# A change to a kernel

A Trainium2 kernel in raw Bass. Each change is traced through the code before it is run; then its result is given, and at the end why.

## The inputs

From the reference program:

~~~python
kernel_name = 'mk_prb_d4_jaxref_r8_2ae51d'
~~~

The reference program's inputs, by name, type and shape:

~~~text
L0_attn_x: float32 [16, 256, 128]
L0_attn_log_A: float32 [128, 64]
L0_attn_B_param: float32 [128, 64]
L0_attn_C_param: float32 [128, 64]
L0_attn_D_param: float32 [128]
L0_attn_log_dt: float32 [128]
L0_attn_ln_gamma: float32 [128]
L0_attn_ln_beta: float32 [128]
L0_attn_W_out: float32 [128, 128]
L0_attn_b_out: float32 [128]
L0_ffn_ln_scale: float32 [128]
L0_ffn_ln_bias: float32 [128]
L0_ffn_gate_w: float32 [8, 128]
L0_ffn_Wg: float32 [8, 128, 256]
L0_ffn_Wu: float32 [8, 128, 256]
L0_ffn_Wd: float32 [8, 256, 128]
L0_ffn_sWg: float32 [128, 256]
L0_ffn_sWu: float32 [128, 256]
L0_ffn_sWd: float32 [256, 128]
L1_attn_Wq: float32 [128, 128]
L1_attn_Wk: float32 [128, 128]
L1_attn_Wv: float32 [128, 128]
L1_attn_Wo: float32 [128, 128]
L1_attn_bo: float32 [128]
L1_ffn_w_gate: int32 [384, 128]
L1_ffn_w_up: int32 [384, 128]
L1_ffn_w_down: int32 [128, 384]
L2_attn_Wq: float32 [128, 128]
L2_attn_bq: float32 [128]
L2_attn_Wk: float32 [128, 128]
L2_attn_bk: float32 [128]
L2_attn_Wv: float32 [128, 128]
L2_attn_bv: float32 [128]
L2_attn_Wo: float32 [128, 128]
L2_attn_bo: float32 [128]
L2_ffn_w1_w: float32 [512, 128]
L2_ffn_w1_s: float32 [512]
L2_ffn_w2_w: float32 [512, 128]
L2_ffn_w2_s: float32 [512]
L2_ffn_h1_w: float32 [512, 512]
L2_ffn_h1_s: float32 [512]
L2_ffn_h2_w: float32 [512, 512]
L2_ffn_h2_s: float32 [512]
L2_ffn_w3_w: float32 [128, 512]
L2_ffn_w3_s: float32 [128]
L3_attn_Wq: float32 [128, 128]
L3_attn_Wk: float32 [128, 128]
L3_attn_Wv: float32 [128, 128]
L3_attn_Wo: float32 [128, 128]
L3_ffn_cn_w1: float32 [128, 128]
L3_ffn_cn_b1: float32 [128]
L3_ffn_cn_w2: float32 [128, 64]
L3_ffn_cn_b2: float32 [64]
L3_ffn_cn_w3: float32 [64, 32]
L3_ffn_cn_b3: float32 [32]
L3_ffn_cn_w4: float32 [32, 1]
L3_ffn_cn_b4: float32 [1]
L3_ffn_gc_w1: float32 [128, 64]
L3_ffn_gc_b1: float32 [64]
L3_ffn_gc_w2: float32 [64, 32]
L3_ffn_gc_b2: float32 [32]
L3_ffn_gc_w3: float32 [32, 1]
L3_ffn_gc_b3: float32 [1]
L3_ffn_adaptive_range: float32 [1]
~~~

## The kernel

This version passes the check below. Parts that the changes do not touch are left out, as marked.

~~~python
from contextlib import ExitStack
import concourse.bass as bass
from concourse import mybir
F32 = mybir.dt.float32
F16 = mybir.dt.float16
I32 = mybir.dt.int32
ALU = mybir.AluOpType
ACT = mybir.ActivationFunctionType
AX = mybir.AxisListType
P = 128
BATCH, SEQ, DM = 16, 256, 128
TILES = BATCH * SEQ // P
CHUNK = 512
NCH = BATCH * SEQ // CHUNK
TPC = CHUNK // P
NST = 64
NE = 8
INTER = 256
IT = INTER // P
HEADS, HD = 16, 8
# ... lines 21 to 24 left out
def sl(i, n):
    return bass.ds(i, n)
def spread(ap, dims):
    return bass.AP(tensor=ap.tensor, offset=ap.offset, ap=[list(ap.ap[0])] + dims)
class Program:
    def __init__(self, nc, ctx, dram, out):
        self.nc, self.ctx, self.dram, self.out = nc, ctx, dram, out
        self.stage_sems = ExitStack()
        self.used = []
    def sem(self, name):
        s = self.stage_sems.enter_context(self.nc.semaphore(name))
        self.used.append(s)
        return s
# ... lines 38 to 46 left out
    def sb(self, name, shape, dt=F32, ctx=None):
        return (ctx or self.ctx).enter_context(self.nc.sbuf_tensor(name, shape, dt))
def norm(k, tag, xh, xl):
# ... lines 50 to 52 left out
    hi_done, lo_done = k.sem(f"{tag}_hi"), k.sem(f"{tag}_lo")
    mv, std, rstd, z = k.mv, k.std, k.rstd, k.z8
    NB = 4
    with nc.Block() as block:
        @block.gpsimd
        def _(pool):
            k.clear_retired(pool)
        @block.vector
        def _(dve):
# ... lines 62 to 64 left out
            def low_part(c):
                dve.wait_ge(hi_done, c + 1)
                at = slice(c * CHUNK, (c + 1) * CHUNK)
                dve.tensor_tensor(xl[:, at], k.ps[:, c % NB, :], xh[:, at], ALU.subtract).then_inc(lo_done, 1)
# ... lines 69 to 78 left out
        def _(act):
            act.activation(std[:], mv[:, :, 1], ACT.Sqrt, bias=k.eps[:, 0:1]).then_inc(std_done, 1)
            for c in range(NCH):
                act.wait_ge(turned, 4 * c + 4)
                act.activation(xh[:, c * CHUNK:(c + 1) * CHUNK], k.ps[:, c % NB, :], ACT.Copy).then_inc(hi_done, 1)
        @block.tensor
        def _(pe):
            for t in range(TILES):
                if t % TPC == 0 and t >= NB * TPC:
                    pe.wait_ge(lo_done, t // TPC - NB + 1)
                pe.wait_ge(z_ready, t + 1)
                pe.transpose(k.ps[:, t // TPC % NB, t % TPC * P:t % TPC * P + P], z[:, t % 8, :], k.ident[:]).then_inc(turned, 1)
    k.free_retired()
KPAD = SEQ + P
XQ = 4
QT = TILES // XQ
PAIRS, N_EX = (NE + 1) * IT, NE + 1
CH = 8
STEPS = DM // CH
# ... lines 98 to 109 stand in the diff
    sb = lambda name, shape, dt=F32: k.sb(name, shape, dt, ctx=ctx)
    shared = sb("gate_up_then_toeplitz", [P, 2 * (NE + 1) * INTER])
    wg = {n: shared[:, m * (NE + 1) * INTER:(m + 1) * (NE + 1) * INTER] for m, n in enumerate("gu")}
    w_hi = {n: sb(f"w_hi_{n}", [P, (NE + 1) * INTER], F16) for n in "gu"}
    w_lo = {n: sb(f"w_lo_{n}", [P, (NE + 1) * INTER], F16) for n in "gu"}
    wd = sb("w_Wd", [P, (NE + 1) * IT * DM])
# ... lines 116 to 120 left out
    xh, xl = sb("ex_x_hi", [P, BATCH * SEQ], F16), sb("ex_x_lo", [P, BATCH * SEQ], F16)
# ... lines 122 to 125 left out
    before, ones16 = sb("tokens_ahead", [P, P], F16), sb("ones16", [P, SEQ], F16)
    no_row = sb("no_row", [P, ROW])
# ... lines 128 to 131 left out
    xg = powers_then_rows[:, 0:XR * TPC * ROW].rearrange("p (m b w) -> p m b w", m=XR, w=ROW)
    kn = sb("ssm_k", [P, 2, SEQ])
# ... lines 134 to 138 left out
    pr, first, second, tmp = (sb(f"gate_{n}", [P, TILES, NE]) for n in ("p", "first", "second", "tmp"))
    red, inv, top = sb("gate_red", [P, TILES]), sb("gate_inv", [P, TILES]), sb("gate_top", [P, 2, TILES])
    chosen = sb("gate_chosen", [P, TILES * NE], F16)
    weight = sb("gate_weight", [P, 2, TILES])
    slot_f, slot = sb("slot_f", [P, TILES]), sb("slot", [P, 2, TILES], U32)
    ends = sb("expert_ends", [P, 2, 4 + NE])
    map_f, expert_map = sb("expert_map_f", [1, BLOCKS]), sb("expert_map", [1, BLOCKS], I32)
    toe = shared[:, 0:2 * CH * SEQ].rearrange("p (m c t) -> p m c t", m=2, c=CH)
    yg = shared[:, 0:YR * 2 * CHUNK].rearrange("p (m k t c) -> p m k t c", m=YR, k=2, c=DM)
    ysb = sb("conv_ysb", [P, 2, 2, SEQ])
    yc = sb("conv_chunk", [P, 2, CHUNK])
    so_far = ysb[:].rearrange("p a b c -> p (a b c)")[:, 0:2 * 48 * NE].rearrange("p (m t e) -> p m t e", m=2, e=NE)
    scratch = yc[:].rearrange("p a b -> p (a b)")
    levels = scratch[:, 0:NE * TILES].rearrange("p (e j) -> p e j", e=NE)
# ... lines 153 to 168 stand in the diff
    v2_done, std2_done, s2_done = k.sem("second_v"), k.sem("second_s"), k.sem("second_r")
    ea_done, step = k.sem("ssm_pre"), k.sem("ssm_step")
    rate_mm, rate_copied, arg_ready, exp_done = k.sem("ssm_rate_mm"), k.sem("ssm_rate"), k.sem("ssm_arg"), k.sem("ssm_exp")
    factors_ready, k_mm, k_copied = k.sem("ssm_factors"), k.sem("ssm_mm"), k.sem("ssm_k_copied")
    k_stored, zero_set, rows_set = k.sem("ssm_stored"), k.sem("ssm_zeroed"), k.sem("stacked_rows_set")
    prepared, logits_done = k.sem("gate_prepared"), k.sem("gate_logits")
    raw_mm, raw_copied = k.sem("gate_raw"), [k.sem(f"gate_raw_copied{m}") for m in range(2)]
# ... lines 176 to 182 stand in the diff
    t_in = [k.sem(f"conv_toeplitz{m}") for m in range(2)]
    c_mm, y_copied, y_stored = k.sem("conv_mm"), k.sem("conv_y"), [k.sem(f"conv_stored{m}") for m in range(2)]
    yc_in, o_mm, o_added = [k.sem(f"out_in{m}") for m in range(2)], k.sem("out_mm"), k.sem("out_added")
    gate_mm, up_mm, sg_ready, h_ready = k.sem("ex_gate"), k.sem("ex_up"), k.sem("ex_silu"), k.sem("ex_h")
    down_mm, acc_done = k.sem("ex_down"), k.sem("ex_acc")
# ... lines 188 to 195 stand in the diff
    lg = k.ps[:, LOGITS, 0:TILES * NE].rearrange("p (t e) -> p t e", e=NE)
    lg_parts = k.ps[:, LOGITS, 0:TILES * NE].rearrange("p (g c t e) -> p g c t e", g=2, c=4, e=NE)
    pick_rows = k.ident[:].rearrange("p (c f) -> p c f", f=32)[:, :, 0:NE]
# ... lines 199 to 205 left out
    def blocks(q):
        return min(TPC, BLOCKS - q * TPC)
# ... lines 208 to 214 left out
    with nc.Block() as block:
        @block.sync
        def _(sp):
# ... lines 218 to 220 left out
            def everywhere(dst, src, sem):
                sp.dma_start(dst[:], bass.AP(tensor=src.tensor, offset=src.offset, ap=[[0, P], [1, DM]])).then_inc(sem, 16)
# ... lines 223 to 226 left out
            sp.dma_start(log_A[:], d["L0_attn_log_A"]).then_inc(rate_in, 16)
# ... lines 228 to 233 left out
            sp.dma_start(C[:], d["L0_attn_C_param"]).then_inc(ssm_in, 16)
            load_x(3)
# ... lines 236 to 255 stand in the diff
            sp.wait_ge(k_copied, 2)
            for j in range(4):
                dst = bass.AP(tensor=k.kpad.tensor, offset=j * KPAD, ap=[[KD, KD], [4 * KPAD, 2 * KD], [1, KD]])
                sp.dma_start(dst, kn[32 * j:32 * j + KD].rearrange("p h (c b) -> p (h c) b", b=KD)).then_inc(k_stored, 16)
# ... lines 260 to 272 left out
            def load_rows(q):
                if q >= XR:
                    sp.wait_ge(q_turned, q - XR + 1)
                    sp.wait_ge(ids_done, q - XR + 1)
                src = rows_in[q * CHUNK:q * CHUNK + blocks(q) * P, :].rearrange("(b p) w -> p b w", p=P)
                sp.dma_start(xg[:, q % XR, 0:blocks(q), :], src).then_inc(xg_in[q % XR], 16)
            toeplitz(0)
            toeplitz(1)
# ... lines 281 to 287 stand in the diff
                if late_step(q) is not None:
                    toeplitz(late_step(q) + 2)
                    store_y(late_step(q))
                c = out_chunk(q + 1)
                if c is not None:
                    if c == 0:
                        sp.wait_ge(map_ready, 1)
# ... lines 295 to 306 left out
                if q == 11:
                    sp.wait_ge(zero_set, 2)
                    zeros = k.zero16[:, 0:SEQ].unsqueeze(1).to_broadcast([P, BATCH, SEQ])
                    ones = ones16[0:HEADS].unsqueeze(1).to_broadcast([HEADS, BATCH, SEQ])
                    for stacks in k.stacked.values():
                        for dst in stacks:
                            sp.dma_start(dst[:, 3], zeros).then_inc(rows_set, 16)
# ... lines 314 to 321 stand in the diff
                for n in range(2):
                    at = n * TOKENS + c * CHUNK
                    sp.dma_start(yg[:, c % YR, n], rows_out[at:at + CHUNK, :].rearrange("(t p) c -> p t c", p=P)
                                 ).then_inc(yg_in[c % YR], 16)
# ... lines 326 to 329 left out
        def _(pool):
            pool.memset(k.ident[:], 0.0).then_inc(const, 1)
# ... lines 332 to 342 left out
            pool.iota(marks_i[:, 0:TILES], pattern=[[P, TILES]], base=0, channel_multiplier=0).then_inc(ids_set, 1)
            pool.iota(marks_i[:, TILES:TILES + BLOCKS], pattern=[[1, BLOCKS]], base=0,
                      channel_multiplier=0).then_inc(ids_set, 1)
            pool.memset(no_row[:], NO_ROW).then_inc(ids_set, 1)
            pool.iota(marks_i[:, TILES + BLOCKS:], pattern=[[P, TILES]], base=0, channel_multiplier=1).then_inc(ids_set, 1)
            pool.wait_ge(ids_set, 4)
            pool.tensor_copy(marks[:], marks_i[:, 0:TILES + BLOCKS]).then_inc(ids_set, 1)
            pool.tensor_copy(z[:, :, DM], marks_i[:, TILES + BLOCKS:]).then_inc(ids_set, 1)
# ... lines 351 to 357 left out
            pool.wait_ge(const, 10)
            pool.affine_select(out=before[:], in_=before[:], compare_op=ALU.is_ge, fill=0.0, base=-1,
# ... lines 360 to 392 stand in the diff
                act.wait_ge(turned, 4 * c + 4)
                act.activation(k.xT[:, c * CHUNK:(c + 1) * CHUNK], k.ps[:, OB[c % 2], :], ACT.Copy).then_inc(xT_ready, 1)
            def high_parts(m):
                act.wait_ge(gu_in[m], 32)
                for n in "gu":
                    act.activation(w_hi[n][:, PARTS[m]], wg[n][:, PARTS[m]], ACT.Copy).then_inc(w_hi_done, 1)
            act.wait_ge(rate_in, 32)
# ... lines 400 to 402 left out
            for q in range(XQ):
# ... lines 404 to 409 left out
                if q == 2:
                    act.wait_ge(rate_mm, 1)
                    act.activation(rate_T[:], rates, ACT.Copy).then_inc(rate_copied, 1)
            high_parts(0)
# ... lines 414 to 416 left out
            act.activation(raw[:, 0, :], k.ps[:, RAW[0], :], ACT.Copy).then_inc(raw_copied[0], 1)
            copy_turned(6)
# ... lines 419 to 424 stand in the diff
                act.wait_ge(gate_mm, n + 1)
# ... lines 426 to 439 stand in the diff
                act.wait_ge(up_mm, (NCH + max(q - 1, 0)) * IT)
# ... lines 441 to 451 stand in the diff
                if q + 1 < QUADS:
                    rows_high(q + 1)
                silu((NCH + q) * IT + 1, blocks(q) * P)
                if q:
                    copy_out(q - 1)
            copy_out(QUADS - 1)
        @block.tensor
        def _(pe):
# ... lines 460 to 466 left out
            def logits(c):
                pe.wait_ge(xT_ready, c + 1)
# ... lines 469 to 472 left out
            def turn_logits():
                for m in range(2):
                    pe.wait_ge(raw_copied[m], 1)
                    for t in range(TPC):
                        pe.matmul(lg_parts[:, m, :, t, :], raw[:, m, t * P:t * P + P], pick_rows, start=True, stop=True,
                                  skip_group_check=True)
                pe.matmul(lb, bias[:], gate[:], start=True, stop=True, skip_group_check=True).then_inc(logits_done, 1)
# ... lines 480 to 494 left out
            def kernel_sums():
                pe.wait_ge(factors_ready, 1)
                pe.wait_ge(chain, 2)
                for c in range(64):
                    j, c4 = c % 4, c // 4
                    for half in range(2):
                        at = slice(64 * half, 64 * half + 64)
                        pe.matmul(k.ps[32 * j:32 * j + KD, KB[half], c4 * KD:c4 * KD + KD], powers[at, 0, c, :],
                                  powers[at, 1, c, :], start=(c4 == 0), stop=False, skip_group_check=True)
                pe.wait_ge(zero_set, 2)
                pe.wait_ge(row_in, 16)
                for half in range(2):
                    for j in range(4):
                        o = k.ps[32 * j:32 * j + KD, KB[half], 0:SEQ].rearrange("p (c b) -> p c b", b=KD)[:, :, KD - 1]
                        row = (half * 4 + j) * KD
                        ins = pe.matmul(o, at_zero[:], d_row[:, row:row + KD], start=False, stop=True,
                                        skip_group_check=True)
                ins.then_inc(k_mm, 1)
            def ranks():
                pe.wait_ge(ident_made, 3)
                pe.wait_ge(chosen_set, 1)
                pe.wait_ge(k_copied, 2)
                pe.matmul(ahead, before[:], chosen[:], start=True, stop=True, skip_group_check=True)
                pe.matmul(totals, ones16[:, 0:P], chosen[:], start=True, stop=True, skip_group_check=True).then_inc(rank_mm, 1)
            def product(bank, n, it, c):
                at = slice(c * CHUNK, (c + 1) * CHUNK)
                own = slice(NE * INTER + it * P, NE * INTER + it * P + P)
                hi, lo = (part[n][:, own] for part in (w_hi, w_lo))
                pe.matmul(k.ps[:, bank, :], hi, xh[:, at], start=True, stop=False)
# ... lines 524 to 529 stand in the diff
                    if n >= 2:
                        pe.wait_ge(sg_ready, n - 1)
                    product(GB[n % 2], "g", it, c).then_inc(gate_mm, 1)
# ... lines 533 to 551 stand in the diff
            def convolve(s):
                m, bank = s % 2, conv_bank(s)
                if s == 0:
                    pe.wait_ge(u_ready, 2 * XQ)
                    pe.wait_ge(slots_ready, 2)
                pe.wait_ge(t_in[m], s // 2 * 16 + 16)
                if s >= 2:
                    pe.wait_ge(y_copied, s - 1 if s < EARLY else s)
                for c in range(CH):
                    g, j = c // 4, c % 4
                    o = k.ps[32 * j:32 * j + BATCH, bank, g * SEQ:g * SEQ + SEQ]
                    pe.matmul(o, u[0][:, :, s * CH + c], toe[:, m, c, :], start=True, stop=False, skip_group_check=True)
                    ins = pe.matmul(o[:, 0:P], u[1][:, :, s * CH + c], toe[:, m, c, P:SEQ], start=False, stop=True,
                                    skip_group_check=True)
                ins.then_inc(c_mm, 1)
            def project_out(c):
# ... lines 568 to 571 left out
                    pe.wait_ge(y_copied, STEPS)
                for t in range(TPC):
# ... lines 574 to 592 stand in the diff
                if q:
                    pe.wait_ge(q_lo, q)
                else:
                    pe.wait_ge(y_copied, EARLY)
                for b in range(blocks(q)):
                    ins = pe.transpose(k.ps[:, ROWS_B, b * P:b * P + P], xg[:, q % XR, b, 0:DM], k.ident[:])
                ins.then_inc(q_turned, 1)
            def quad(q, own, it):
                n = (NCH + q) * IT + it
                for name, bank, free, made in (("g", GB[n % 2], sg_ready, gate_mm), ("u", UB[n % 2], h_ready, up_mm)):
# ... lines 603 to 620 stand in the diff
                    turn_rows(q + 1)
                quad(q, own, 1)
                if q:
                    down(NCH + q - 1, last)
                if late_step(q) is not None:
                    convolve(late_step(q))
                if out_chunk(q) is not None:
                    if out_chunk(q) == 0:
                        pe.wait_ge(wout_in, 16)
# ... lines 630 to 635 stand in the diff
            def statistics(q):
                dve.wait_ge(x_in[q], 16)
# ... lines 638 to 642 left out
            def normalize(q):
# ... lines 644 to 646 left out
                for t in range(q * QT, q * QT + QT):
                    dve.tensor_scalar(zt(t), k.x[:, t, :], mv[:, t, 0:1], rstd[:, t:t + 1],
                                      ALU.subtract, ALU.mult).then_inc(z_ready, 1)
            def low_parts(m):
                for i, n in enumerate("gu"):
                    dve.wait_ge(w_hi_done, 2 * m + i + 1)
                    dve.tensor_tensor(w_lo[n][:, PARTS[m]], wg[n][:, PARTS[m]], w_hi[n][:, PARTS[m]],
                                      ALU.subtract).then_inc(w_lo_done, 1)
            n_chain = 0
            def link(ins):
                nonlocal n_chain
                n_chain += 1
                ins.then_inc(chain, 1)
                dve.wait_ge(chain, n_chain)
# ... lines 661 to 697 left out
            def kernel_factors():
                dve.wait_ge(exp_done, 1)
                dve.tensor_tensor(powers[:, 0], powers[:, 0], rate_T[:, 1, :].unsqueeze(2).to_broadcast([P, P // 2, KD]),
                                  ALU.mult).then_inc(factors_ready, 1)
            def gate_probabilities():
                dve.wait_ge(exped, 1)
                link(dve.tensor_reduce(red[:], pr[:], AX.X, ALU.add))
                link(dve.reciprocal(inv[:], red[:]))
                link(dve.tensor_tensor(pr[:], pr[:], rows(inv[:]), ALU.mult))
            def pick(out, values, highest):
                link(dve.tensor_reduce(highest, values[:], AX.X, ALU.max))
                link(dve.tensor_tensor(out[:], values[:], rows(highest), ALU.is_equal))
                link(dve.tensor_tensor(out[:], out[:], each(order[:]), ALU.mult))
                link(dve.tensor_reduce(red[:], out[:], AX.X, ALU.max))
                link(dve.tensor_tensor(out[:], out[:], rows(red[:]), ALU.is_equal))
            def pick_second():
                link(dve.scalar_tensor_tensor(out=tmp[:], in0=first[:], scalar=-2.0, in1=pr[:], op0=ALU.mult, op1=ALU.add))
                pick(second, tmp, top[:, 1, :])
                dve.tensor_tensor(chosen[:].rearrange("p (t e) -> p t e", e=NE), first[:], second[:],
                                  ALU.add).then_inc(chosen_set, 1)
            def gate_weights():
                link(dve.tensor_tensor(red[:], top[:, 0, :], top[:, 1, :], ALU.add))
# ... lines 720 to 725 stand in the diff
            def slots():
                dve.wait_ge(rank_mm, 1)
                link(dve.tensor_copy(so_far[:, 0, 16:48, :], totals.rearrange("p (t e) -> p t e", e=NE)))
                for i in range(5):
                    back = 1 << i
                    link(dve.tensor_tensor(so_far[:, (i + 1) % 2, 16:48, :], so_far[:, i % 2, 16:48, :],
                                           so_far[:, i % 2, 16 - back:48 - back, :], ALU.add))
                dve.wait_ge(ids_set, 5)
# ... lines 734 to 741 left out
                link(dve.scalar_tensor_tensor(out=pos, in0=each(ends[:, 1, 3:3 + NE]), scalar=float(P), in1=pos,
                                              op0=ALU.mult, op1=ALU.add))
                for n, own in enumerate((first, second)):
                    link(dve.tensor_tensor(tmp[:], own[:], pos, ALU.mult))
                    link(dve.tensor_reduce(slot_f[:], tmp[:], AX.X, ALU.add))
                    dve.tensor_copy(slot[:, n, :], slot_f[:]).then_inc(slots_ready, 1)
                    dve.wait_ge(slots_ready, n + 1)
            def map_blocks():
# ... lines 750 to 756 stand in the diff
                                             op0=ALU.mult, op1=ALU.mult).then_inc(scaled, 1)
                dve.wait_ge(scaled, q * QT + QT)
                at = slice(q * QT // 2, q * QT // 2 + QT // 2)
                for half in range(2):
                    dve.tensor_tensor(u[half][:, at, :], u[half][:, at, :],
                                      beta[:].unsqueeze(1).to_broadcast([P, QT // 2, DM]), ALU.add).then_inc(u_ready, 1)
            def gated(g, it, cols=CHUNK):
                n = g * IT + it
# ... lines 765 to 768 left out
                dve.tensor_tensor(h[:, g % 3, it, 0:cols], sg[:, n % 2, 0:cols], k.ps[:, UB[n % 2], 0:cols],
                                  ALU.mult).then_inc(h_ready, 1)
            def residual(c):
                at = slice(c * TPC, c * TPC + TPC)
                dve.tensor_tensor(k.x[:, at, :], k.x[:, at, :], z[:, at, 0:DM], ALU.add).then_inc(x_plus, 1)
                dve.wait_ge(x_plus, 2 * c + 1)
                dve.tensor_tensor(k.x[:, at, :], k.x[:, at, :], b_out[:].unsqueeze(1).to_broadcast([P, TPC, DM]),
                                  ALU.add).then_inc(x_plus, 1)
            def add(c):
                dve.wait_ge(down_mm, c + 1)
                dve.wait_ge(x_plus, 2 * c + 2)
                xc = k.x[:, c * TPC:c * TPC + TPC, :]
                dve.tensor_tensor(xc, xc, k.ps[:, OB[c % 2], :].rearrange("p (t c) -> p t c", c=P),
                                  ALU.add).then_inc(acc_done, 1)
            def copy_y(s):
                m = s % 2
                dve.wait_ge(c_mm, s + 1)
                if s >= 2:
                    dve.wait_ge(y_stored[m], s // 2 * 64)
                bank = k.ps[:, conv_bank(s), :]
                back = bass.AP(tensor=bank.tensor, offset=bank.offset + SEQ - 1,
                               ap=[list(bank.ap[0]), [SEQ, 2], [-1, SEQ]])
                dve.tensor_copy(ysb[:, m], back).then_inc(y_copied, 1)
            def add_out(c):
                dve.wait_ge(o_mm, c + 1)
                xc = k.x[:, c * TPC:c * TPC + TPC, :]
                dve.tensor_tensor(xc, xc, k.ps[:, CB[1], :].rearrange("p (t c) -> p t c", c=P),
                                  ALU.add).then_inc(o_added, 1)
# ... lines 797 to 851 stand in the diff
                gated(NCH + q, 0, blocks(q) * P)
                if q + 1 < QUADS:
                    rows_low(q + 1)
                gated(NCH + q, 1, blocks(q) * P)
                if late_step(q) is not None:
                    copy_y(late_step(q))
                if out_chunk(q) is not None:
# ... lines 859 to 871 left out
        self.hi = k.sb(f"{tag}_hi_sb", [P, HB, 2, CHUNK], F16, ctx=ctx)
        self.lo = k.sb(f"{tag}_lo_sb", [P, HB, 2, CHUNK], F16, ctx=ctx)
# ... lines 874 to 885 left out
def front(k, at, z_out, wq, wk, wv, aggregated):
    nc, tag = k.nc, at.tag
    aggr_done, std_done, rstd_done = k.sem(f"{tag}_aggr"), k.sem(f"{tag}_std"), k.sem(f"{tag}_rstd")
    z_ready, turned, xT_ready = k.sem(f"{tag}_z"), k.sem(f"{tag}_turned"), k.sem(f"{tag}_xT")
    qk_mm, v_mm = k.sem(f"{tag}_qk"), k.sem(f"{tag}_v")
    hi_done, lo_done, v_done = k.sem(f"{tag}_hi"), k.sem(f"{tag}_lo"), k.sem(f"{tag}_vd")
    T_B, Q_B, K_B, V_B = (0, 1), (2, 3), (4, 5), (6, 7)
    mv, std, rstd = k.mv, k.std, k.rstd
    hi, lo, stored = at.hi, at.lo, at.stored
    with nc.Block() as block:
# ... lines 896 to 898 left out
        def _(pool):
            k.clear_retired(pool)
        @block.tensor
        def _(pe):
            def project(c):
                xc = k.xT[:, c * CHUNK:(c + 1) * CHUNK]
# ... lines 905 to 925 left out
        def _(act):
# ... lines 927 to 945 left out
        def _(dve):
# ... lines 947 to 958 left out
            def low_parts(c):
                for n, bank in enumerate((Q_B[c % 2], K_B[c % 2])):
                    dve.wait_ge(hi_done, c * 2 + n + 1)
                    if c >= HB:
                        dve.wait_ge(stored[c % HB], c // HB * 64)
                    dve.tensor_tensor(lo[:, c % HB, n, :], k.ps[:, bank, :], hi[:, c % HB, n, :],
                                      ALU.subtract).then_inc(lo_done, 1)
# ... lines 966 to 979 left out
        def _(sp):
# ... lines 981 to 1000 left out
def attend(k, at, wo, bo):
    nc, tag = k.nc, at.tag
    scale = 1.0 / float(HD) ** 0.5
# ... lines 1004 to 1016 left out
    with ExitStack() as st, nc.Block() as block:
# ... lines 1018 to 1028 left out
        def steps(engine, step):
            def of(s):
# ... lines 1031 to 1039 left out
        def _(sp):
# ... lines 1041 to 1069 left out
        def _(pool):
# ... lines 1071 to 1094 left out
        def _(pe):
# ... lines 1096 to 1196 left out
        def _(act):
# ... lines 1198 to 1223 left out
        def _(dve):
# ... lines 1225 to 1281 left out
def ffn1(k):
# ... lines 1283 to 1286 left out
    with ExitStack() as st, nc.Block() as block:
# ... lines 1288 to 1302 left out
        def _(pool):
# ... lines 1304 to 1307 left out
            for n, name in enumerate(L2_SPLIT):
                hi, lo, full = flat(k.w_hi[name]), flat(k.w_lo[name]), flat(w[name])
# ... lines 1310 to 1313 left out
        def _(pe):
            pe.wait_ge(dequant, 3)
            def gated(c):
                i = c[0] * 2 + c[1]
                xc = k.xT[:, sl(i * CHUNK, CHUNK)]
# ... lines 1319 to 1334 left out
        def _(act):
# ... lines 1336 to 1343 left out
        def _(dve):
# ... lines 1345 to 1370 left out
def layer2_body(k, xh, xl):
# ... lines 1372 to 1381 left out
    scale = 1.0 / float(HD) ** 0.5
    MXS, TLS = 2, 10
    with ExitStack() as st, nc.Block() as block:
# ... lines 1385 to 1402 left out
        def _(pool):
# ... lines 1404 to 1407 left out
            for c in range(NCH):
                xc = k.x[:, c * TPC:c * TPC + TPC, :]
# ... lines 1410 to 1412 left out
        def _(pe):
# ... lines 1414 to 1417 left out
            with pe.Fori(0, NCH // 2) as pair:
                for i in (pair * 2, pair * 2 + 1):
# ... lines 1420 to 1424 left out
                    def from_x(bank, name, t):
                        hi, lo = (part[name][:, t * P:t * P + P] for part in (k.w_hi, k.w_lo))
                        return product(bank, hi, lo, xh[:, at], xl[:, at], True, True)
                    def hidden(name, h_hi, h_lo, t, kt):
                        hi, lo = (part[name][:, kt, t * P:t * P + P] for part in (k.w_hi, k.w_lo))
# ... lines 1430 to 1477 left out
        def _(act):
            act.sem_inc(g2_done, 4)
            act.wait_ge(prep, 2)
            with act.Fori(0, NCH // 2) as pair:
                for i in (pair * 2, pair * 2 + 1):
# ... lines 1483 to 1485 left out
                    def silu(t):
                        act.wait_ge(a_mm, i * 8 + 2 * t + 1)
                        act.wait_ge(h_ready, i * 4 + t + 1)
                        act.activation(sg[:, t % 2, :], k.ps[:, t % 2, :], ACT.Silu,
                                       scale=w["s1"][:, t:t + 1]).then_inc(sg_ready, 1)
# ... lines 1491 to 1512 left out
                    for t in range(KT2):
# ... lines 1514 to 1516 left out
                        act.activation(h2_hi[:, t, :], k.ps[:, t, :], ACT.Gelu,
                                       scale=w["hs1"][:, t:t + 1]).then_inc(hi2_done, 1)
# ... lines 1519 to 1523 left out
        def _(dve):
# ... lines 1525 to 1530 left out
            with dve.Fori(0, NCH // 2) as pair:
                for i in (pair * 2, pair * 2 + 1):
                    n = 0
                    def link(ins):
                        nonlocal n
                        n += 1
                        ins.then_inc(tail_step, 1)
                        dve.wait_ge(tail_step, i * TLS + n)
# ... lines 1539 to 1568 left out
                    for j in range(WIN):
                        ins = dve.tensor_tensor(e[:, j], bank(W_B[j]), mx[:], ALU.subtract)
# ... lines 1571 to 1614 left out
    for part, name in ((k.w_hi, "hi"), (k.w_lo, "lo")):
        for n in L2_SPLIT:
            part[n] = k.sb(f"w_{name}_{n}", list(k.w[n].shape), F16, ctx=c)
def layer2(k):
    with ExitStack() as c:
        xh, xl = k.sb("f2_x_hi", [P, BATCH * SEQ], F16, ctx=c), k.sb("f2_x_lo", [P, BATCH * SEQ], F16, ctx=c)
# ... lines 1621 to 1623 left out
def global_net(k, beta):
    nc, w = k.nc, k.w
    v, a, m = k.sem("g_dve"), k.sem("g_act"), k.sem("g_pe")
    with ExitStack() as st, nc.Block() as block:
# ... lines 1628 to 1631 left out
        def _(dve):
# ... lines 1633 to 1646 left out
        def _(pe):
# ... lines 1648 to 1654 left out
        def _(act):
# ... lines 1656 to 1664 left out
GT = GC * TPC
def coupling(k, beta, z):
# ... lines 1667 to 1675 left out
    HT = GT // 2
    LAST = CYCLES - 1
    with ExitStack() as st, nc.Block() as block:
# ... lines 1679 to 1689 left out
        def _(pe):
# ... lines 1691 to 1718 left out
            def half(g, y, other, other_y):
# ... lines 1720 to 1734 left out
        def _(act):
# ... lines 1736 to 1753 left out
            def half(g, y, other, other_y):
# ... lines 1755 to 1769 left out
        def _(dve):
# ... lines 1771 to 1778 left out
            def twisted(g, y, h):
                at, own = slice(g * GT + h * HT, g * GT + h * HT + HT), slice(h * HT, h * HT + HT)
# ... lines 1781 to 1797 left out
        def _(pool):
# ... lines 1799 to 1803 left out
        def _(sp):
# ... lines 1805 to 1846 left out
        at = Heads(k, "at1", a)
# ... lines 1848 to 1854 left out
        k.ps = ctx.enter_context(nc.psum_tensor("banks", [P, 8, 512], F32))
        k.x = k.sb("x_res", [P, TILES, DM])
        k.xT = k.sb("xnT", [P, BATCH * SEQ])
        k.ident, k.ident16 = k.sb("ident", [P, P]), k.sb("ident16", [P, P], F16)
# ... lines 1859 to 1867 left out
        k.w, k.loads, k.w_hi, k.w_lo = {}, [], {}, {}
        def weight(c, name, shape, src, dt=F32):
# ... lines 1870 to 1937 left out
~~~

## The check

Each version is built for the chip and then run in the instruction-level simulator with its race detector on. The run must end, and the outputs must be finite and agree with the reference within bounds. A version can fail by a data race, a semaphore race, a deadlock, NaN or inf, wrong values, a read of memory that it has not written, or a refusal by the build. The simulator fills memory that was never written with NaN and refuses most reads of bytes that still belong to an earlier tile. The race detector takes semaphore waits and drains, with what follows from them, as order. Queue order serves between TensorE's matmuls and transposes, except in the row-tile case below; on another engine it does not order a compute instruction's write after an earlier compute instruction's read, whatever the distance. It also counts as data races, when nothing orders them, two engines on one PSUM bank and 32-partition quadrant, reads included; two matmuls from different row tiles of one tiling mode into one bank and quadrant; and two Pool instructions in which different Q7 cores both read or both write the same 16 partitions, the cores being counted from each operand's start partition. A wait on an engine's compute instruction covers its earlier compute instructions. Most reads of SBUF or PSUM bytes last written under another tensor's name are refused, padding included.

## Change 1, to the kernel above

~~~diff
--- before.py
+++ after.py
@@ -98,12 +98,13 @@
 KD = 16
 U32 = mybir.dt.uint32
 TOKENS = BATCH * SEQ
-ROW = DM + 1
+ROW = DM + 2
 BLOCKS = (2 * TOKENS + NE * (P - 1)) // P
 QUADS = -(-BLOCKS // TPC)
 NO_ROW = 2.0 * TOKENS
 EARLY = 12
 XR, YR = 3, 4
+AHEAD = 6
 def layer0(k, ctx):
     nc, d = k.nc, k.dram
     k.late0 = [late for layer, late in k.late.items() if 0 < layer < UPTO]
@@ -153,16 +154,16 @@
     pos = scratch[:, NE * TILES:2 * NE * TILES].rearrange("p (t e) -> p t e", e=NE)
     passed = scratch[0:1, 0:BLOCKS * NE].rearrange("p (b e) -> p b e", e=NE)
     sg, h = sb("ex_sg", [P, 2, CHUNK]), sb("ex_h_sb", [P, 3, IT, CHUNK])
+    ids, row_weight = sb("rows_back_to", [P, YR, TPC], U32), sb("rows_weight", [P, YR, TPC])
     xqh, xql = (xh[:, m * 2 * CHUNK:(m + 1) * 2 * CHUNK].rearrange("p (m t) -> p m t", m=2) for m in range(2))
-    ysc = xl[:].bitcast(F32)[:, 0:2 * CHUNK].rearrange("p (m b c) -> p m b c", m=2, c=DM)
-    ids = sb("rows_back_to", [P, XR, TPC], U32)
+    ysc = xl[:].bitcast(F32).rearrange("p (m b c) -> p m b c", m=YR, c=DM)
     st, mv, std, rstd = k.st, k.mv, k.std, k.rstd
     rows_in = nc.dram_tensor("expert_rows", (BLOCKS * P, ROW), F32).ap()
     rows_out = nc.dram_tensor("expert_outs", (2 * TOKENS, DM), F32).ap()
     x_in = [k.sem(f"x_arrived{q}") for q in range(XQ)]
     ssm_in, gate_in, ln_in = k.sem("ssm_weights_in"), k.sem("gate_weights_in"), k.sem("ln_weights_in")
     gu_in = [k.sem(f"gate_up_in{m}") for m in range(2)]
-    wd_in, wout_in, rate_in, row_in = k.sem("down_in"), k.sem("w_out_in"), k.sem("ssm_rate_in"), k.sem("ssm_row_in")
+    wds_in, wd_in, wout_in, rate_in, row_in = k.sem("shared_down_in"), k.sem("down_in"), k.sem("w_out_in"), k.sem("ssm_rate_in"), k.sem("ssm_row_in")
     const, ident_made, ids_set = k.sem("constants"), k.sem("ident_made"), k.sem("token_ids")
     stats_done, aggr_done, std_done = k.sem("n0_stats"), k.sem("n0_aggr"), k.sem("n0_std")
     rstd_done, z_ready, turned, xT_ready = k.sem("n0_rstd"), k.sem("n0_z"), k.sem("n0_turned"), k.sem("n0_xT")
@@ -176,7 +177,7 @@
     chain, exped, chosen_set, rank_mm = k.sem("gate_chain"), k.sem("gate_exp"), k.sem("gate_chosen"), k.sem("gate_ranks")
     slots_ready, map_ready = k.sem("slots_ready"), k.sem("map_ready")
     rows_blank, id_moved = k.sem("rows_blank"), k.sem("id_moved")
-    rows_sent = k.ctx.enter_context(nc.semaphore("rows_sent"))
+    rows_sent = [k.ctx.enter_context(nc.semaphore(f"rows_sent{m}")) for m in range(2)]
     x_plus, w_hi_done, w_lo_done = k.sem("x_plus"), k.sem("w_hi"), k.sem("w_lo")
     hi_done, lo_done = k.sem("ex_xh"), k.sem("ex_xl")
     scaled, u_ready = k.sem("conv_scaled"), k.sem("conv_u")
@@ -188,8 +189,8 @@
     xg_in, q_turned = [k.sem(f"rows_in{m}") for m in range(XR)], k.sem("rows_turned")
     q_hi, q_lo, ids_done = k.sem("rows_hi_done"), k.sem("rows_lo_done"), k.sem("rows_ids")
     out_copied = k.sem("expert_out_copied")
-    out_sent = [k.ctx.enter_context(nc.semaphore(f"expert_out_sent{m}")) for m in range(2)]
-    yg_in, combined, halved = [k.sem(f"outs_in{m}") for m in range(YR)], k.sem("combined"), k.sem("combined_first")
+    out_sent = [k.ctx.enter_context(nc.semaphore(f"expert_out_sent{m}")) for m in range(YR)]
+    yg_in, sum_mm, combined = [k.sem(f"outs_in{m}") for m in range(YR)], k.sem("outs_summed"), k.sem("combined")
     GB, UB, OB, CB = (0, 1), (2, 3), (4, 5), (6, 7)
     LOGITS, RATES, KB, RAW, ROWS_B = 4, 3, (7, 6), (6, 7), 6
     PARTS = (slice(NE * INTER, N_EX * INTER), slice(0, NE * INTER))
@@ -236,20 +237,20 @@
             for n in "gu":
                 sp.dma_start(wg[n][:, PARTS[0]], d["L0_ffn_sW" + n]).then_inc(gu_in[0], 16)
             sp.dma_start(wd[:, NE * IT * DM:].rearrange("p (t d) -> p t d", t=IT),
-                         d["L0_ffn_sWd"].rearrange("(t p) d -> p t d", p=P)).then_inc(wd_in, 16)
+                         d["L0_ffn_sWd"].rearrange("(t p) d -> p t d", p=P)).then_inc(wds_in, 16)
             sp.dma_start(d_row[:], d["D_row"].rearrange("(a p) -> a p", a=1)).then_inc(row_in, 16)
             everywhere(gamma, d["L0_attn_ln_gamma"], ln_in)
             everywhere(beta, d["L0_attn_ln_beta"], ln_in)
             everywhere(b_out, d["L0_attn_b_out"], ln_in)
-            sp.wait_ge(ids_set, 3)
-            sp.dma_start(rows_in.rearrange("(n p) w -> p n w", p=P),
-                         no_row[:].unsqueeze(1).to_broadcast([P, BLOCKS, ROW])).then_inc(rows_blank, 16)
             for n in "gu":
                 sp.dma_start(wg[n][:, PARTS[1]].rearrange("p (e i) -> p e i", i=INTER),
                              d["L0_ffn_W" + n].rearrange("e p i -> p e i")).then_inc(gu_in[1], 16)
             for e in range(NE):
                 sp.dma_start(wd[:, e * IT * DM:(e + 1) * IT * DM].rearrange("p (t d) -> p t d", t=IT),
                              d["L0_ffn_Wd"][e].rearrange("(t p) d -> p t d", p=P)).then_inc(wd_in, 16)
+            sp.wait_ge(ids_set, 3)
+            sp.dma_start(rows_in.rearrange("(n p) w -> p n w", p=P),
+                         no_row[:].unsqueeze(1).to_broadcast([P, BLOCKS, ROW])).then_inc(rows_blank, 16)
             sp.dma_start(w_out[:], d["W_outT"]).then_inc(wout_in, 16)
             sp.wait_ge(zero_set, 1)
             sp.dma_start(k.kpad[:, SEQ:KPAD], zero[:]).then_inc(k_stored, 16)
@@ -281,7 +282,8 @@
             for s in range(EARLY):
                 toeplitz(s + 2)
                 store_y(s)
-            sp.wait_ge(rows_sent, 2 * TILES * 16)
+            for m in range(2):
+                sp.wait_ge(rows_sent[m], TILES * 16)
             for q in range(XR):
                 load_rows(q)
             for q in range(QUADS):
@@ -314,8 +316,8 @@
                     sp.wait_ge(rows_set, 64)
                     for _, ks in k.stacked.values():
                         sp.dma_start(ks[0:P:HD, 3], ones).then_inc(rows_set, 16)
-            for m in range(2):
-                sp.wait_ge(out_sent[m], sum(blocks(q) for q in range(m, QUADS, 2)) * 16)
+            for m in range(YR):
+                sp.wait_ge(out_sent[m], sum(blocks(q) for q in range(m, QUADS, YR)) * 16)
             for c in range(NCH):
                 if c >= YR:
                     sp.wait_ge(combined, c - YR + 1)
@@ -360,33 +362,28 @@
                                pattern=[[1, P]], channel_multiplier=-1).then_inc(ident_made, 1)
             pool.affine_select(out=k.mask_qk[:], in_=k.mask_qk[:], compare_op=ALU.is_ge, fill=MASKED,
                                base=0, pattern=[[0, 4], [-1, P]], channel_multiplier=1)
-            def split_x(c):
-                at = slice(c * CHUNK, (c + 1) * CHUNK)
-                pool.wait_ge(xT_ready, c + 1)
-                pool.tensor_copy(xh[:, at], k.xT[:, at]).then_inc(hi_done, 1)
-                pool.wait_ge(hi_done, c + 1)
-                pool.tensor_tensor(xl[:, at], k.xT[:, at], xh[:, at], ALU.subtract).then_inc(lo_done, 1)
-            for c in range(NCH):
-                split_x(c)
             pool.wait_ge(ids_set, 6)
             pool.wait_ge(z_ready, TILES)
             pool.wait_ge(rows_blank, 16)
             for n in range(2):
                 pool.wait_ge(slots_ready, n + 1)
-                if n:
-                    pool.wait_ge(rows_sent, TILES * 16)
-                    pool.tensor_scalar(z[:, :, DM], z[:, :, DM], float(TOKENS), None, ALU.add).then_inc(id_moved, 1)
-                    pool.wait_ge(id_moved, 1)
-                for t in range(TILES):
-                    pool.indirect_dma_start(rows_in, bass.IndirectOffsetOnAxis(ap=slot[:, n, t:t + 1], axis=0),
-                                            z[:, t, :], None).then_inc(rows_sent, 16)
+                for m in range(2):
+                    at = slice(m * TILES // 2, (m + 1) * TILES // 2)
+                    if n:
+                        pool.wait_ge(rows_sent[m], TILES // 2 * 16)
+                        pool.tensor_scalar(z[:, at, DM], z[:, at, DM], float(TOKENS), None, ALU.add).then_inc(id_moved, 1)
+                        pool.tensor_copy(z[:, at, DM + 1], weight[:, 1, at]).then_inc(id_moved, 1)
+                        pool.wait_ge(id_moved, 2 * m + 2)
+                    for t in range(m * TILES // 2, (m + 1) * TILES // 2):
+                        pool.indirect_dma_start(rows_in, bass.IndirectOffsetOnAxis(ap=slot[:, n, t:t + 1], axis=0),
+                                                z[:, t, :], None).then_inc(rows_sent[m], 16)
             for q in range(QUADS):
                 pool.wait_ge(ids_done, q + 1)
                 pool.wait_ge(out_copied, q + 1)
                 for b in range(blocks(q)):
-                    pool.indirect_dma_start(rows_out, bass.IndirectOffsetOnAxis(ap=ids[:, q % XR, b:b + 1], axis=0),
-                                            ysc[:, q % 2, b, :], None, bounds_check=2 * TOKENS - 1,
-                                            oob_is_err=False).then_inc(out_sent[q % 2], 16)
+                    pool.indirect_dma_start(rows_out, bass.IndirectOffsetOnAxis(ap=ids[:, q % YR, b:b + 1], axis=0),
+                                            ysc[:, q % YR, b, :], None, bounds_check=2 * TOKENS - 1,
+                                            oob_is_err=False).then_inc(out_sent[q % YR], 16)
         @block.scalar
         def _(act):
             def copy_turned(c):
@@ -419,6 +416,9 @@
             copy_turned(7)
             act.wait_ge(arg_ready, 2)
             act.activation(powers, powers, ACT.Exp).then_inc(exp_done, 1)
+            for c in range(NCH):
+                at = slice(c * CHUNK, (c + 1) * CHUNK)
+                act.activation(xh[:, at], k.xT[:, at], ACT.Copy).then_inc(hi_done, 1)
             act.wait_ge(chain, 4)
             act.activation(pr[:], pr[:], ACT.Exp).then_inc(exped, 1)
             def silu(n, cols=CHUNK):
@@ -426,14 +426,12 @@
                 if n >= 2:
                     act.wait_ge(h_ready, n - 1)
                 act.activation(sg[:, n % 2, 0:cols], k.ps[:, GB[n % 2], 0:cols], ACT.Silu).then_inc(sg_ready, 1)
+            act.wait_ge(k_mm, 1)
+            for half in range(2):
+                act.activation(kn[:, half, :], k.ps[:, KB[half], 0:SEQ], ACT.Copy).then_inc(k_copied, 1)
+            high_parts(1)
             for n in range(NCH * IT):
                 silu(n)
-                if n == 5:
-                    act.wait_ge(k_mm, 1)
-                    for half in range(2):
-                        act.activation(kn[:, half, :], k.ps[:, KB[half], 0:SEQ], ACT.Copy).then_inc(k_copied, 1)
-                if n == 7:
-                    high_parts(1)
             def rows_high(q):
                 cols = blocks(q) * P
                 act.wait_ge(q_turned, q + 1)
@@ -441,11 +439,12 @@
                 act.activation(xqh[:, q % 2, 0:cols], k.ps[:, ROWS_B, 0:cols], ACT.Copy).then_inc(q_hi, 1)
             def copy_out(q):
                 act.wait_ge(down_mm, NCH + q + 1)
-                if q >= 2:
-                    act.wait_ge(out_sent[q % 2], q // 2 * TPC * 16)
-                act.activation(ysc[:, q % 2, 0:blocks(q), :],
-                               k.ps[:, OB[q % 2], 0:blocks(q) * P].rearrange("p (b c) -> p b c", c=DM),
-                               ACT.Copy).then_inc(out_copied, 1)
+                if q >= YR:
+                    act.wait_ge(out_sent[q % YR], q // YR * TPC * 16)
+                for b in range(blocks(q)):
+                    ins = act.activation(ysc[:, q % YR, b, :], k.ps[:, OB[q % 2], b * P:b * P + P], ACT.Copy,
+                                         scale=row_weight[:, q % YR, b:b + 1])
+                ins.then_inc(out_copied, 1)
             rows_high(0)
             for q in range(QUADS):
                 silu((NCH + q) * IT, blocks(q) * P)
@@ -524,6 +523,7 @@
                 pe.matmul(k.ps[:, bank, :], hi, xl[:, at], start=False, stop=False)
                 return pe.matmul(k.ps[:, bank, :], lo, xh[:, at], start=False, stop=True)
             def gate_up(c):
+                pe.wait_ge(hi_done, c + 1)
                 pe.wait_ge(lo_done, c + 1)
                 for it in range(IT):
                     n = c * IT + it
@@ -533,19 +533,15 @@
                     if n >= 2:
                         pe.wait_ge(h_ready, n - 1)
                     product(UB[n % 2], "u", it, c).then_inc(up_mm, 1)
-                    if n == 0:
-                        turn_logits()
             def down(g, own=None):
                 if g >= NCH + 2:
                     pe.wait_ge(out_copied, g - NCH - 1)
                 elif g >= 2:
                     pe.wait_ge(acc_done, g - 1)
-                else:
-                    pe.wait_ge(chain, 2)
                 pe.wait_ge(h_ready, (g + 1) * IT)
                 for t in range(TPC if own is None else len(own)):
                     for it in range(IT):
-                        at = (NE if own is None else own[t]) * (IT * DM) + it * DM
+                        at = (NE * INTER if own is None else own[t]) + it * DM
                         ins = pe.matmul(k.ps[:, OB[g % 2], t * P:t * P + P], h[:, g % 3, it, t * P:t * P + P],
                                         wd[:, sl(at, DM)], start=(it == 0), stop=(it == IT - 1), skip_group_check=True)
                 ins.then_inc(down_mm, 1)
@@ -574,19 +570,20 @@
                     ins = pe.matmul(k.ps[:, CB[1], t * P:t * P + P], yc[:, c % 2, t * P:t * P + P], w_out[:],
                                     start=True, stop=True)
                 ins.then_inc(o_mm, 1)
+            turn_logits()
+            kernel_sums()
+            ranks()
             pe.wait_ge(w_lo_done, 2)
             for c in range(NCH):
                 gate_up(c)
                 if c == 1:
-                    pe.wait_ge(wd_in, 16 * N_EX)
-                if c == 2:
-                    kernel_sums()
-                if c == 3:
-                    ranks()
+                    pe.wait_ge(wds_in, 16)
                 if c:
                     down(c - 1)
+                if c >= 2:
+                    convolve(c - 2)
             down(NCH - 1)
-            for s in range(EARLY):
+            for s in range(NCH - 2, EARLY):
                 convolve(s)
             def turn_rows(q):
                 pe.wait_ge(xg_in[q % XR], q // XR * 16 + 16)
@@ -603,18 +600,24 @@
                     pe.wait_ge(free, n - 1)
                     for b, e in enumerate(own):
                         o, x_hi, x_lo = k.ps[:, bank, b * P:b * P + P], xqh[:, q % 2, b * P:b * P + P], xql[:, q % 2, b * P:b * P + P]
-                        hi, lo = (part[name][:, sl(e * INTER + it * P, P)] for part in (w_hi, w_lo))
+                        hi, lo = (part[name][:, sl(e + it * P, P)] for part in (w_hi, w_lo))
                         pe.matmul(o, hi, x_hi, start=True, stop=False, skip_group_check=True)
                         pe.matmul(o, hi, x_lo, start=False, stop=False, skip_group_check=True)
                         ins = pe.matmul(o, lo, x_hi, start=False, stop=True, skip_group_check=True)
                     ins.then_inc(made, 1)
             pe.wait_ge(map_ready, 1)
             pe.wait_ge(w_lo_done, 4)
-            turn_rows(0)
+            pe.wait_ge(wd_in, 16 * NE)
             last = None
             for q in range(QUADS):
-                own = [pe.value_load(expert_map[0:1, q * TPC + b:q * TPC + b + 1], min_val=0, max_val=NE)
-                       for b in range(blocks(q))]
+                if q % AHEAD == 0:
+                    _, first_columns = nc.values_load_multi_w_load_instructions(
+                        expert_map[0:1, q * TPC:min((q + AHEAD) * TPC, BLOCKS)], engines=(mybir.EngineType.PE,),
+                        min_val=0, max_val=NE * INTER,
+                        skip_runtime_bounds_check_because="a count of at most NE ends, times INTER")
+                own = first_columns[q % AHEAD * TPC:q % AHEAD * TPC + blocks(q)]
+                if q == 0:
+                    turn_rows(0)
                 pe.wait_ge(q_lo, q + 1)
                 quad(q, own, 0)
                 if q + 1 < QUADS:
@@ -630,6 +633,14 @@
                     project_out(out_chunk(q))
                 last = own
             down(NCH + QUADS - 1, last)
+            for c in range(NCH):
+                pe.wait_ge(yg_in[c % YR], c // YR * 32 + 32)
+                if c >= YR:
+                    pe.wait_ge(combined, c - YR + 1)
+                for n in range(2):
+                    ins = pe.matmul(k.ps[:, c % YR, :], k.ident[:], yg[:, c % YR, n].rearrange("p t c -> p (t c)"),
+                                    start=(n == 0), stop=(n == 1))
+                ins.then_inc(sum_mm, 1)
         @block.vector
         def _(dve):
             dve.memset(k.ps[:], 0.0)
@@ -720,6 +731,8 @@
                 link(dve.tensor_scalar(red[:], red[:], EPS, None, ALU.add))
                 link(dve.reciprocal(inv[:], red[:]))
                 link(dve.tensor_tensor(weight[:], top[:], inv[:].unsqueeze(1).to_broadcast([P, 2, TILES]), ALU.mult))
+                dve.wait_ge(ids_set, 6)
+                link(dve.tensor_copy(z[:, :, DM + 1], weight[:, 0, :]))
             def clear_sums():
                 link(dve.memset(so_far[:, :, 0:16, :], 0.0))
                 link(dve.memset(ends[:], 0.0))
@@ -750,7 +763,7 @@
                 link(dve.tensor_tensor(passed, block_of[0:1].unsqueeze(2).to_broadcast([1, BLOCKS, NE]),
                                        ends[0:1, 1, 4:].unsqueeze(1).to_broadcast([1, BLOCKS, NE]), ALU.is_ge))
                 link(dve.tensor_reduce(map_f[:], passed, AX.X, ALU.add))
-                dve.tensor_copy(expert_map[:], map_f[:]).then_inc(map_ready, 1)
+                dve.tensor_scalar(expert_map[:], map_f[:], float(INTER), None, ALU.mult).then_inc(map_ready, 1)
             def second_norm(q):
                 for t in range(q * QT, q * QT + QT):
                     dve.scalar_tensor_tensor(out=u[t % 2][:, t // 2, :], in0=zt(t), scalar=s2[:, t:t + 1], in1=gamma[:],
@@ -797,55 +810,55 @@
             def rows_low(q):
                 cols = blocks(q) * P
                 dve.wait_ge(q_hi, q + 1)
-                if q >= XR:
-                    dve.wait_ge(out_sent[(q - XR) % 2], ((q - XR) // 2 + 1) * TPC * 16)
+                if q >= YR:
+                    dve.wait_ge(out_sent[q % YR], q // YR * TPC * 16)
                 dve.tensor_tensor(xql[:, q % 2, 0:cols], k.ps[:, ROWS_B, 0:cols], xqh[:, q % 2, 0:cols],
                                   ALU.subtract).then_inc(q_lo, 1)
-                dve.tensor_copy(ids[:, q % XR, 0:blocks(q)], xg[:, q % XR, 0:blocks(q), DM]).then_inc(ids_done, 1)
+                dve.tensor_copy(row_weight[:, q % YR, 0:blocks(q)], xg[:, q % XR, 0:blocks(q), DM + 1])
+                dve.tensor_copy(ids[:, q % YR, 0:blocks(q)], xg[:, q % XR, 0:blocks(q), DM]).then_inc(ids_done, 1)
             def combine(c):
-                at = slice(c * TPC, c * TPC + TPC)
-                dve.wait_ge(yg_in[c % YR], c // YR * 32 + 32)
-                for n in range(2):
-                    for t in range(TPC):
-                        T = c * TPC + t
-                        ins = dve.scalar_tensor_tensor(out=k.x[:, T, :], in0=yg[:, c % YR, n, t, :],
-                                                       scalar=weight[:, n, T:T + 1], in1=k.x[:, T, :],
-                                                       op0=ALU.mult, op1=ALU.add)
-                    if n == 0:
-                        ins.then_inc(halved, 1)
-                        dve.wait_ge(halved, c + 1)
-                ins.then_inc(combined, 1)
+                xc = k.x[:, c * TPC:c * TPC + TPC, :]
+                dve.wait_ge(sum_mm, c + 1)
+                dve.tensor_tensor(xc, xc, k.ps[:, c % YR, :].rearrange("p (t c) -> p t c", c=P), ALU.add).then_inc(combined, 1)
                 dve.wait_ge(combined, c + 1)
                 for t in range(c * TPC, c * TPC + TPC):
                     dve.bn_stats(st[:, t, :], k.x[:, t, :]).then_inc(stats_done, 1)
                 dve.wait_ge(stats_done, TILES + c * TPC + TPC)
                 for t in range(c * TPC, c * TPC + TPC):
                     dve.bn_aggr(mv[:, t, :], st[:, t, :])
+            def low_part(c):
+                at = slice(c * CHUNK, (c + 1) * CHUNK)
+                dve.wait_ge(hi_done, c + 1)
+                dve.tensor_tensor(xl[:, at], k.xT[:, at], xh[:, at], ALU.subtract).then_inc(lo_done, 1)
+            kernel_factors()
+            clear_sums()
+            gate_probabilities()
+            pick(first, pr, top[:, 0, :])
+            pick_second()
+            gate_weights()
+            slots()
+            low_part(0)
+            low_parts(1)
             dve.wait_ge(ln_in, 48)
-            clear_sums()
+            second_norm(0)
+            low_part(1)
             for c in range(NCH):
                 for it in range(IT):
                     gated(c, it)
-                if c == 0:
-                    kernel_factors()
-                    gate_probabilities()
-                    pick(first, pr, top[:, 0, :])
-                if c == 1:
-                    pick_second()
-                    gate_weights()
+                if c + 1 < XQ:
+                    second_norm(c + 1)
+                if c + 2 < NCH:
+                    low_part(c + 2)
                 if c == 3:
-                    slots()
-                    low_parts(1)
-                if c == 4:
                     map_blocks()
-                if 4 <= c < 4 + XQ:
-                    second_norm(c - 4)
                 residual(c)
                 if c:
                     add(c - 1)
+                if c >= 3:
+                    copy_y(c - 3)
             add(NCH - 1)
             dve.wait_ge(acc_done, NCH)
-            for s in range(EARLY):
+            for s in range(NCH - 3, EARLY):
                 copy_y(s)
             rows_low(0)
             for q in range(QUADS):
~~~

### Trace

1. The hunks in order.
- ROW becomes 130, and AHEAD = 6.
- `ids` and the new `row_weight` have YR = 4 slots; `ysc` covers all of `xl`.
- `wds_in`, two `rows_sent`, four `out_sent` and `sum_mm` appear; `halved` goes.
- SP: the blank-row DMA moves behind the expert weights, and the waits follow the split semaphores.
- Pool: `split_x` goes; the scatter runs in halves and carries a weight column.
- ACT: `xh` chunks, an early `kn` copy and `high_parts(1)`, and a scaled `copy_out` per block.
- PE: `turn_logits`, `kernel_sums` and `ranks` move first; convolutions interleave; `down` loses `chain >= 2`; map loads are batched; sums go to banks 0..3.
- DVE: the gate work runs before the chunks, with `low_part`, a scaled map and a PSUM `combine`.

2. Sizes. `xl` is 4096 fp16, so 2048 fp32 = 4*4*128, which fits `ysc`. `xg` needs 3*4*130 = 1560 words; `powers` uses 2*64*16 = 2048 words of the same tensor. Other growth is small: 16 bytes for `ids`, 64 for `row_weight`, and one word per row elsewhere. The allocation of `z` is left out; its existing column DM implies width ROW.

3. Does every row have a weight before it is scattered? `gate_weights` waits `ids_set` 6 and writes `z[:, :, DM + 1]` from `weight[:, 0]`. Both precede `slots_ready`, for which Pool waits. For n=1, m=0 Pool waits `rows_sent[0]` 256 = 16 DMAs * 16, all that is outstanding there, rewrites both columns and waits `id_moved` 2; for m=1 it waits 4. SP waits 512 per semaphore, the total of both passes. Blank rows hold 8192 in every column, finite, and their id 8192 exceeds the bound 8191, so they are dropped. Closed.

4. Was the removed `chain >= 2` in `down` guarding LOGITS, bank 4? `down(0)` waits `h_ready` 2, given by DVE after `gate_probabilities`, which follows the logits reads. `turn_logits` also writes bank 4, which ACT's `copy_turned(6)` reads. `logits(c)` waits `xT_ready >= c + 1` on PE; its calls are in left-out lines, but the raw logits for chunks 4..7 must exist before `raw_copied[1]`, and PE issues them before `turn_logits`. The order follows from the PE wait for chunk 7.

5. The front as a cycle test. ACT exps `powers`, copies `xh`, waits `chain` 4, gives `exped`, then waits `k_mm`. DVE does `kernel_factors`, then `clear_sums`, then waits `exped`. Even if `chain` 3 and 4 came from `clear_sums`, DVE reaches them without needing `exped`. PE does `turn_logits`, `kernel_sums` (factors, `chain` 2), then `ranks` (`chosen_set`, `k_copied` 2). ACT gives `k_copied` after `exped` and `k_mm`; DVE gives `chosen_set` before `rank_mm` is needed. Then `high_parts(1)` brings `w_hi_done` to 4 for `low_parts(1)`. No cycle.

6. ACT reads `k.xT` that ACT wrote. Is chunk 7 complete? `copy_turned(7)` is followed by a wait, the Exp and seven `xh` copies before chunk 7 is read. The Trainium skill's VectorE page finds a same-engine read-after-write stale between consecutive instructions and reports that one intervening op removes it; this is a read after a write at distance, not a write after a read. Chunks 0 to 6 lie as far back or farther. This stays a small residual risk.

7. Chunk loop. At c=2 PE runs `gate_up(2)`, `down(1)`, `convolve(0)`; the last needs `u_ready` 8. DVE gives 2 before the loop and 2 each at c=0, 1, 2, with the last after `gated(2)`, which needs only `gate_up(2)`. At c=3 DVE waits `c_mm` 1 in `copy_y(0)`, already on its way. At c=4 `convolve(2)` needs `y_copied` 1, from DVE c=3, whose `add(2)` needs `down(2)` of PE c=3. At c=7 PE does `convolve(5)`, DVE `copy_y(4)`; the tails start at 6 and 5, so each step occurs once. `low_part(c + 2)` keeps `lo_done` ahead: `gate_up(5)` needs 6, given at DVE c=3.

8. Shared scratch and banks. `copy_y(0)` overwrites `so_far` after linked reads and `slots_ready`; `map_blocks` reads scratch at c=3 before SP loads `yc` behind `map_ready`. Convolution banks follow `slots_ready` and Toeplitz data, which itself needs `k_copied`. The Toeplitz load's guard on `shared` is left out and unchanged.

9. Expert rings. `rows_low(4)` waits `out_sent[0]` 64, quad 0's four DMAs; `copy_out(0)` runs on ACT at q=1 and `rows_low(4)` on DVE at q=3. For q=17 the wait is 256 = quads 1, 5, 9, 13. SP expects (4*4+3)*16 = 304 there. `row_weight` has no increment of its own, yet the later `h_ready` covers it, then `down_mm` orders ACT's read. Its reuse passes through `out_copied` and `out_sent`. `load_rows` waits `ids_done`, which covers the earlier weight read. A [P,1] scale is a legal ACTIVATE operand.

10. Map. Values are e*256, at most 2048. `w_hi` starts at e*INTER + it*P, and `wd` at e*IT*DM = e*256: equal strides. Loads occur at q=0, 6, 12 with 24, 24, 23 values; q=17 takes indices 20..22. `last` keeps four old values over a reload. Whether register supply suffices is builder behaviour that no printed line denies. `wd_in` 128 matches eight DMAs and `wds_in` 16 one.

11. Combination. PE writes bank c%4 after the last `down`, whose `h_ready` wait covers all DVE reads and, through `sg_ready` use, ACT's reads of banks 0 and 1. For c=4 it waits `combined` 1. Identity times `yg`, n=0 with start and n=1 accumulating, gives the sum of rows already weighted. DVE waits `sum_mm`; SP reloads `yg` after `combined`. Only k.x and one PSUM input enter the add.

12. The forecast is a pass. The riskiest new access is `copy_out` reading `row_weight`; `pe.wait_ge(h_ready, (g + 1) * IT)` followed by `down_mm` closes it. ACT reading its own `xT` and the batched register loads leave the remaining doubt.

Verdict before the run: it passes the check (chance of passing: 77 in 100).

### Result

The version failed with a data race.

~~~text
RaceCondition: Single-core race (core 0)
READ(xnT) without proper synchronization with prior op WRITE(xnT) which is Activation instruction #18, but this READ is only synchronized with Activation instructions through #13.
Prior Instruction I-877 : ACT Activation wait:S[n0_turned]>=28 out=[dt.float32@xnT_set+3072:[[4096, 128], [1, 512]]] in=[dt.float32@banks_set+2048:[[4096, 128], [1, 512]], 0, 1, 0] func=ActivationFunctionType.Copy  update:S[n0_xT]++1
Current Instruction I-888 : ACT Activation out=[dt.float16@ex_x_hi_set+3072:[[4096, 128], [1, 512]]] in=[dt.float32@xnT_set+3072:[[4096, 128], [1, 512]], 0, 1, 0] func=ActivationFunctionType.Copy  update:S[ex_xh]++1
~~~

## Trying a fix

Step 6 found this residual risk. I-888 reads `xnT` from 3072, chunk 6, which I-877, ACT instruction #18, wrote; ACT's known order stops at #13. The new `xh` copies need a completion wait: `xT_ready` c + 1.

~~~diff
--- before.py
+++ after.py
@@ -419,4 +419,5 @@
             for c in range(NCH):
                 at = slice(c * CHUNK, (c + 1) * CHUNK)
+                act.wait_ge(xT_ready, c + 1)
                 act.activation(xh[:, at], k.xT[:, at], ACT.Copy).then_inc(hi_done, 1)
             act.wait_ge(chain, 4)
~~~

Each `copy_turned(c)` increments `xT_ready`, so the wait for c + 1 covers chunks 0 to c if the left-out calls run in chunk order, as the PE wait in `logits` also expects. All eight increments are issued before the loop, so ACT cannot block itself, and no space is added. What weighs against a pass is a second fault behind the first: the batched map loads, the moved gate work or the left-out buffer overlaps. Chance of passing: 73 in 100.

The patched version passed the check.

The run confirms that the completion wait on `xT_ready` closes the reported race and that no second fault follows; the patched version was not run on a chip. It cures the fault and keeps the split on ACT. Per chunk, it gives up only ACT's freedom to start a copy before that chunk's write is complete. "All eight increments are issued before the loop" rests partly on left-out lines: only the calls for chunks 6 and 7 are printed.

## Why change 1 failed

The check decides this case: waits and drains, with what follows from them, make order, and queue position on ACT did not serve for this read after a write. Before the change, Pool's `split_x` held the protection in `pool.wait_ge(xT_ready, c + 1)`.

Chip harm is unclear: the stale reads that the Trainium skill's VectorE page measured include a ScalarE accumulator case, but eight ACT instructions stand between this pair. Harm looks unlikely, and this form was not run on a chip.

The trace in hindsight. Step 6 found the exact place and let it go: "this is a read after a write at distance, not a write after a read". It took a chip measurement about intervening ops as if the race detector counted distance. The `arg_ready` wait before the Exp does not show that chunks 6 and 7 are complete, and step 6 never tested that.

Step 12 then ranked `row_weight` as the riskiest access and reduced the unclosed pair to remaining doubt. The `h_ready` and `down_mm` chain it cites does order that access, and the patched version keeps it. The counts in steps 9 and 10 (256, 304, and 24, 24, 23) hold.

To carry over. When work moves onto the engine that produced its input, carry over the consumer's wait on the producer's semaphore, unless another wait or an explicit drain already shows that the producing instruction is complete. For this check, intervening ACT instructions do not replace a completion wait on a read after a write.
